# A change to a kernel

A Trainium2 kernel in raw Bass. Each change is traced through the code before it is run; then its result is given, and at the end why.

## The inputs

From the reference program:

~~~python
kernel_name = 'mk_perceiver_d1_seqx_r8_60ffd0'
~~~

The reference program's inputs, by name, type and shape:

~~~text
x: float32 [1, 128, 512]
ctx_4096: float32 [1, 2048, 512]
L0_xattn_Wq: float32 [1536, 512]
L0_xattn_Wk: float32 [384, 512]
L0_xattn_Wv: float32 [384, 512]
L0_xattn_Wo: float32 [512, 1536]
L0_attn_W_in: float32 [2048, 512]
L0_attn_conv_w: float32 [1024, 4]
L0_attn_conv_b: float32 [1024]
L0_attn_Wx: float32 [64, 1024]
L0_attn_dt_ln_w: float32 [32]
L0_attn_b_ln_w: float32 [16]
L0_attn_c_ln_w: float32 [16]
L0_attn_Wdt: float32 [1024, 32]
L0_attn_dt_bias: float32 [1024]
L0_attn_A: float32 [1024, 16]
L0_attn_D_param: float32 [1024]
L0_attn_W_out: float32 [512, 1024]
L0_ffn_gate_w: int32 [512, 1792]
L0_ffn_gate_z: int32 [4, 1792]
L0_ffn_gate_s: float32 [4, 1792]
L0_ffn_up_w: int32 [512, 1792]
L0_ffn_up_z: int32 [4, 1792]
L0_ffn_up_s: float32 [4, 1792]
L0_ffn_down_w: int32 [1792, 512]
L0_ffn_down_z: int32 [14, 512]
L0_ffn_down_s: float32 [14, 512]
~~~

## The kernel

This version passes the check below. Parts that the changes do not touch are left out, as marked.

~~~python
from contextlib import ExitStack
import concourse.bass as bass
from concourse import mybir
F32 = mybir.dt.float32
F32R = mybir.dt.float32r
I32 = mybir.dt.int32
ALU = mybir.AluOpType
ACT = mybir.ActivationFunctionType
AX_X = mybir.AxisListType.X
P = 128
T = 128
D = 512
KD = D // P
CTX = 2048
S = CTX + T
KV, G, HD = 4, 4, 96
HK = HD + 1
VW = HD + 2
CH = 256
NCH = 1 + CTX // CH
KT = S // P
NT = KV * KT
LAG = 4
NP = LAG + 1
DI = 1024
DT = DI // P
N = 16
R = 32
TAPS = 4
I = 1792
IT = I // P
GI = 4
ZC = 448
DVE_STEPS = ((2, 5, 8, 11, 14), (2, 5, 8, 11, 14), (2, 5, 8, 11, 14), (1, 3, 5, 7, 9, 11, 13, 15))
DT_B_C = ((0, R), (R, R + N), (R + N, R + 2 * N))
SCALE = float(HD) ** -0.5
LN_EPS = 1e-5
RMS_EPS = 1e-6
def chunk_cols(j):
    return (CTX, CTX + T) if j == 0 else ((j - 1) * CH, j * CH)
def build(nc, A, out):
    with ExitStack() as ctx:
        count = [0]
        def sem(name):
            return ctx.enter_context(nc.semaphore(name))
        def bank(name):
            return ctx.enter_context(nc.psum_tensor(name, [P, 512], F32))
        def at(offset, name, shape, dt=F32):
            with ExitStack() as hold:
                if offset:
                    count[0] += 1
                    hold.enter_context(nc.sbuf_tensor(f"skip{count[0]}", [P, offset // 4], F32))
                return hold.enter_context(nc.sbuf_tensor(name, shape, dt))
        class Row:
            def __init__(self, start):
                self.at = start
            def put(self, name, shape, dt=F32):
                n = 4
                for s in shape[1:]:
                    n *= s
                t = at(self.at, name, shape, dt)
                self.at += (n + 31) // 32 * 32
                return t
        fixed = Row(0)
        x_res = fixed.put("x_res", [P, D])
        x_n = fixed.put("x_n", [P, D])
        ident = fixed.put("ident", [P, P])
# ... lines 68 to 72 left out
        stats = fixed.put("stats", [P, 8])
        norm = fixed.put("norm", [P, 8])
# ... lines 75 to 84 left out
        KH = keys.put("KH", [HK, KV, S], F32R)
        kl_at = keys.at
        KL = keys.put("KL", [HK, KV, S], F32R)
        vh_at = keys.at
        VH = keys.put("VH", [P, KV, KT, VW], F32R)
        vl_at = keys.at
        VL = keys.put("VL", [P, KV, KT, VW], F32R)
        q_at = keys.at
        QH = keys.put("QH", [HK, KV, G * T], F32R)
        QL = keys.put("QL", [HK, KV, G * T], F32R)
        r_at = keys.at
        proj = Row(r_at)
        WKH, WKL, WVH, WVL = [proj.put(n, [P, KD, KV * HD], F32R) for n in ("WKH", "WKL", "WVH", "WVL")]
        HH = [proj.put(f"HH{i}", [P, KD, CH], F32R) for i in range(2)]
        HL = [proj.put(f"HL{i}", [P, KD, CH], F32R) for i in range(2)]
        c_raw = [proj.put(f"c_raw{i}", [P, KD, CH]) for i in range(2)]
        w_raw = [proj.put(f"w_raw{i}", [P, KD, KV * HD]) for i in range(2)]
        att = Row(r_at)
        PR = [att.put(f"PR{i}", [P, G * T]) for i in range(3)]
        PH = [att.put(f"PH{i}", [P, G * T], F32R) for i in range(NP)]
        PL = [att.put(f"PL{i}", [P, G * T], F32R) for i in range(NP)]
        WO = [att.put(f"WO{i}", [HD, G, D]) for i in range(2)]
# ... lines 107 to 110 left out
        ZB = D * 4
# ... lines 112 to 135 left out
        x_T = x_n[:, :].rearrange("p (k t) -> p k t", k=KD)
# ... lines 137 to 147 left out
        banks = [bank(f"bank{i}") for i in range(8)]
        aux = [[banks[4], banks[5]], [banks[6], banks[7]]]
        names = (
            "x_in wk_in wv_in wo_in0 wo_in1 wout_in winu_in wing_in wx_in par_in ctx_in0 ctx_in1 wq_in0 wq_in1 "
            "z_in0 z_in1 z_in2 wgate_in wup_in wdn_in out_done "
            "consts pads stat_ok rstd_ok xn_ok wk_split wv_split ctx_split wraw_free wq_free raw_free "
            "kv_filled kv_high kv_free aux_filled0 aux_filled1 aux_free0 aux_free1 q_high xT_copy xT_high tail_low "
            "proj_done q_ok max_ok negmax_ok s_filled exp_ok pl_pool pl_dve pv_ok head_done o_raw_ok sums_filled recip_ok x_acc ident_ok "
            "deq_sub deq_pool deq_dve x2T_tr x2T_ok u_filled g_filled conv_a conv_ok sil_a u_ok gsil_a gs_ok "
            "ssm_filled rms_ok spn_ok bc_split tr_filled dt_ok dt_one diag_ok delta_filled neg_ok nabs_ok dl_a delta_ok du_ok "
            "bb_filled bb_ok zero_ok dA_ok dBu_dve dBu_pool scan_ok yc_ok y_filled y2_ok y2_used x2_ok x3T_tr x3T_ok "
            "gu_filled fs_a h_part h_ok gu_free down_filled fin_ok act_seq dve_seq"
        ).split()
        q = {n: sem(n) for n in names}
# ... lines 162 to 165 left out
        def add_aux(item):
            aux_items.append(item)
# ... lines 168 to 191 left out
        for half in range(2):
            add_aux(("pr", KV - 1, half))
        aux_index = {it: i for i, it in enumerate(aux_items)}
        def aux_of(item):
            i = aux_index[item]
            return i % 2, i // 2
        def projected(h):
            pair, k = aux_of(("pr", h, 1))
            return aux_filled[pair], k + 1
        def piece(kind, g, c):
            if kind == "down":
                return w_dn[:, g, :] if g < IT - 1 else w_dnx[:, 0, :]
            return (w_gate if kind == "gate" else w_up)[:, g, c * ZC:(c + 1) * ZC]
        units = [u for h in range(KV) for u in units_of(h)]
        owner = [h for h in range(KV) for _ in units_of(h)]
        def zeros_at(u):
            return z_b[u % 3 if u % 3 < 2 else (2, 3, 3, 4)[owner[u]]]
        def scales_at(u):
            return s_b[u % 3 if u % 3 < 2 else (2, 3, 3, 4)[owner[u]]]
        def scaled(u):
            kinds = [units[i][0] == "down" for i in range(u + 1)]
            if kinds[-1]:
                return q["deq_dve"], sum(kinds)
            return q["deq_pool"], len(kinds) - sum(kinds)
        def deq_at(s):
            h, t = s // KT, s % KT
            return (1 + (t == KT - 1)) * int(h >= 1 and t >= 7) if h < KV else 0
        def on_dve(s):
            h, t = s // KT, s % KT
            return t in DVE_STEPS[h]
        def low_part(s):
            n = sum(on_dve(i) for i in range(s + 1))
            return (q["pl_dve"], n) if on_dve(s) else (q["pl_pool"], s + 1 - n)
        def u_bank(i):
            return banks[(0, 1, 6, 7)[i // 2]]
        def bcast(k):
            return ((B_b if k < 4 else C_b)[:, 4 * (k % 4):4 * (k % 4) + 4, :],
                    banks[(0, 1, 4, 5)[k % 4]][:, :].rearrange("p (i t) -> p i t", i=4))
        block = ctx.enter_context(nc.Block())
        @block.sync
        def _(sp_q):
            def load(dst, src, s):
                sp_q.dma_start(dst, src).then_inc(q[s], 16)
# ... lines 235 to 263 left out
            def load_unit():
                nonlocal unit
                if unit >= 3:
                    sp_q.wait_ge(*scaled(unit - 3))
                if zeros_at(unit) is z_b[4]:
                    sp_q.wait_ge(*projected(KV - 1))
                kind, g, c = units[unit]
                n = D if kind == "down" else ZC
                for dst, src in ((zeros_at(unit), A[kind + "_z"]), (scales_at(unit), A[kind + "_s"])):
                    load(dst[:, 0:n], src[g:g + 1, c * n:(c + 1) * n].to_broadcast([P, n]), f"z_in{unit % 3}")
                unit += 1
            for h in range(KV):
# ... lines 276 to 286 left out
                load(w_dn[:, lo:min(hi, IT - 1), :].bitcast(I32), A["down_w"][:, lo:min(hi, IT - 1), :], "wdn_in")
                if hi == IT:
                    load(w_dnx[:].bitcast(I32), A["down_w"][:, IT - 1:IT, :], "wdn_in")
                if h == KV - 2:
                    load(w_inu[:], A["w_in"][:, :, 0:DI], "winu_in")
                while unit < len(units) and owner[unit] == h:
                    load_unit()
                if h + 2 < KV:
                    sp_q.wait_ge(*projected(h))
                    load(WO[h % 2][:], A["wo"][:, (h + 2) * G:(h + 3) * G, :], f"wo_in{h % 2}")
# ... lines 297 to 300 left out
        def _(pool):
            pool.memset(ident[:], 0.0).then_inc(q["zero_ok"], 1)
            pool.memset(eps[:, 0:1], LN_EPS)
            pool.memset(eps[:, 1:2], RMS_EPS)
            pool.memset(neg_max[:], 0.0)
            pool.memset(one[:], 1.0)
            pool.wait_ge(q["zero_ok"], 1)
            pool.affine_select(out=ident[:], in_=ident[:], compare_op=ALU.not_equal, fill=1.0, base=0,
                               pattern=[[-1, P]], channel_multiplier=1).then_inc(q["consts"], 1)
# ... lines 310 to 327 left out
            def scale_unit():
                nonlocal unit
                kind, g, c = units[unit]
                if kind != "down":
                    pool.wait_ge(q["deq_sub"], unit + 1)
                    w = piece(kind, g, c)
                    pool.tensor_tensor(w, w, scales_at(unit)[:, 0:ZC], ALU.mult).then_inc(q["deq_pool"], 1)
                unit += 1
# ... lines 336 to 352 left out
            for i in range(1, DT):
                if i >= 3:
                    pool.wait_ge(q["y_filled"], i - 2)
                pool.tensor_tensor(dBu[i % 3][:], B_b[:], du[:, i:i + 1, :].to_broadcast([P, N, T]),
                                   ALU.mult).then_inc(q["dBu_pool"], 1)
        @block.scalar
        def _(act):
            def rstd(src, dst, e, scale=1.0):
                act.activation(dst, src, ACT.Ln, bias=e, scale=scale).then_inc(q["act_seq"], 1)
                seq[0] += 1
                act.wait_ge(q["act_seq"], seq[0])
                return act.activation(dst, dst, ACT.Exp, scale=-0.5)
            seq = [0]
            def chain(ins):
                ins.then_inc(q["act_seq"], 1)
                seq[0] += 1
                act.wait_ge(q["act_seq"], seq[0])
            act.preload_act_table_set("natural_log_exp_and_others")
            act.wait_ge(q["consts"], 1)
            act.wait_ge(q["stat_ok"], 1)
            rstd(stats[:, 7:8], norm[:, 0:1], eps[:, 0:1]).then_inc(q["rstd_ok"], 1)
            def evac_aux(item):
                pair, k = aux_of(item)
                act.wait_ge(aux_filled[pair], k + 1)
                src = aux[pair][0]
                if item[0] == "xT":
                    v = src[:, :].rearrange("p (k t) -> p k t", k=KD)
                    act.activation(x_nT[:], v, ACT.Copy).then_inc(q["xT_copy"], 1)
                    act.activation(HH[0][:, :, 0:T], v, ACT.Copy).then_inc(q["xT_high"], 1)
                elif item[0] == "q":
                    act.activation(QH[0:HD, item[1], :], src[0:HD, :], ACT.Copy).then_inc(q["q_high"], 1)
                elif item[0] == "nm":
                    act.activation(QH[HD:HK, item[1], :], src[HD:HK, :], ACT.Copy).then_inc(aux_free[pair], 1)
            evac_aux(("xT",))
            n = 0
            for j in range(NCH):
                lo, hi = chunk_cols(j)
                for part in range(kv_parts(j)):
                    act.wait_ge(q["kv_filled"], n + 1)
                    src = banks[n % 4]
                    if part < 2:
                        for dst, v in key_moves(KH, src, part, lo, hi):
                            last = act.activation(dst, v, ACT.Copy)
                        last.then_inc(q["kv_high"], 1)
                    else:
                        v = src[:, 0:KV * HD].rearrange("p (h d) -> p h d", h=KV)
                        act.activation(VH[:, :, lo // P + part - 2, 0:HD], v, ACT.Copy).then_inc(q["kv_high"], 1)
                    n += 1
                for item in pre[j]:
                    if item[0] in ("q", "nm"):
                        evac_aux(item)
            for s in range(NT + LAG):
# ... lines 405 to 415 left out
                if s >= LAG and (s - LAG) % KT == KT - 1:
                    hd = (s - LAG) // KT
                    act.wait_ge(q["head_done"], hd + 1)
                    if hd >= 1:
                        act.wait_ge(*projected(hd - 1))
                    act.activation(o_raw[:], banks[2][0:HK, :], ACT.Copy).then_inc(q["o_raw_ok"], 1)
                for item in step_extra[s]:
                    if item[0] == "nm":
# ... lines 424 to 427 left out
            last.then_inc(q["diag_ok"], 1)
            act.wait_ge(q["stat_ok"], 2)
            rstd(stats[:, 7:8], norm[:, 0:1], eps[:, 0:1]).then_inc(q["rstd_ok"], 1)
            act.wait_ge(q["x2T_tr"], 1)
            act.activation(x_T, banks[4][:, :].rearrange("p (k t) -> p k t", k=KD), ACT.Copy).then_inc(q["x2T_ok"], 1)
            def sigmoid(dst, src):
                chain(act.activation(dst, src, ACT.Exp, scale=-1.0))
                chain(act.activation(dst, dst, ACT.Ln, bias=1.0))
                return act.activation(dst, dst, ACT.Exp, scale=-1.0)
            for p in range(DT // 2):
                act.wait_ge(q["u_filled"], p + 1)
                for i in (2 * p, 2 * p + 1):
                    last = act.activation(u_c[:, i, :], u_bank(i)[:, (i % 2) * T:(i % 2 + 1) * T], ACT.Identity,
                                          bias=conv_b[:, i:i + 1], scale=conv_w[:, i, TAPS - 1:TAPS])
                last.then_inc(q["conv_a"], 1)
            def gate_sigmoid(half):
                act.wait_ge(q["g_filled"], half + 1)
                sigmoid(g_s[:, 4 * half:4 * half + 4, :],
                        banks[2 + half][:, :].rearrange("p (i t) -> p i t", i=4)).then_inc(q["gsil_a"], 1)
            for half in range(2):
                sl = slice(4 * half, 4 * half + 4)
                act.wait_ge(q["conv_ok"], 4 * (half + 1))
                sigmoid(sig[:, sl, :], u_c[:, sl, :]).then_inc(q["sil_a"], 1)
            gate_sigmoid(0)
            act.wait_ge(q["ssm_filled"], 1)
# ... lines 453 to 458 left out
            act.wait_ge(q["tr_filled"], 1)
            act.activation(dt_t[0:R, :], banks[5][0:R, 0:T], ACT.Copy).then_inc(q["dt_ok"], 1)
            gate_sigmoid(1)
            for half in range(2):
# ... lines 463 to 466 left out
            act.wait_ge(q["delta_ok"], 2)
            act.wait_ge(q["zero_ok"], 2)
            for i in range(DT):
                if i >= 2:
                    act.wait_ge(q["scan_ok"], i - 1)
                for m in range(N):
                    last = act.activation(dA[i % 2][:, m, 1:T], delta[:, i, 1:T], ACT.Exp, scale=a_par[:, i, m:m + 1])
                    if (m + 1) % (N // 2) == 0:
                        last.then_inc(q["dA_ok"], 1)
            act.wait_ge(q["stat_ok"], 3)
            rstd(stats[:, 7:8], norm[:, 0:1], eps[:, 0:1]).then_inc(q["rstd_ok"], 1)
            act.wait_ge(q["x3T_tr"], 1)
            act.activation(x_T, banks[4][:, :].rearrange("p (k t) -> p k t", k=KD), ACT.Copy).then_inc(q["x3T_ok"], 1)
            for m in range(ffn_groups()):
                n = min(GI, IT - GI * m) * T
                act.wait_ge(q["gu_filled"], m + 1)
# ... lines 483 to 486 left out
        def _(dve):
            seq = [0]
            def chain(ins):
                ins.then_inc(q["dve_seq"], 1)
                seq[0] += 1
                dve.wait_ge(q["dve_seq"], seq[0])
            def norm_rows(k):
                chain(dve.bn_stats(stats[:, 0:6], x_res[:]))
                dve.bn_aggr(stats[:, 6:8], stats[:, 0:6]).then_inc(q["stat_ok"], 1)
                dve.wait_ge(q["stat_ok"], k + 1)
                dve.wait_ge(q["rstd_ok"], k + 1)
                dve.tensor_scalar(x_n[:], x_res[:], stats[:, 6:7], norm[:, 0:1],
                                  ALU.subtract, ALU.mult).then_inc(q["xn_ok"], 1)
            dve.wait_ge(q["x_in"], 16)
            norm_rows(0)
            dve.wait_ge(q["consts"], 1)
            dve.tensor_copy(ident_r[:], ident[:]).then_inc(q["ident_ok"], 1)
            dve.wait_ge(q["wk_in"], 16)
            chain(dve.tensor_copy(WKH[:], w_raw[0][:]))
            dve.tensor_tensor(WKL[:], w_raw[0][:], WKH[:].bitcast(F32), ALU.subtract).then_inc(q["wk_split"], 1)
            pair, k = aux_of(("xT",))
            dve.wait_ge(q["xT_high"], 1)
            dve.tensor_tensor(HL[0][:, :, 0:T], aux[pair][0][:, :].rearrange("p (k t) -> p k t", k=KD),
                              HH[0][:, :, 0:T].bitcast(F32), ALU.subtract).then_inc(q["tail_low"], 1)
            dve.wait_ge(q["tail_low"], 1)
            dve.sem_inc(aux_free[pair], 1)
            dve.wait_ge(q["wk_split"], 1)
            dve.sem_inc(q["wraw_free"], 1)
            dve.wait_ge(q["wv_in"], 16)
            chain(dve.tensor_copy(WVH[:], w_raw[1][:]))
# ... lines 517 to 519 left out
            def take_aux(item):
                pair, k = aux_of(item)
                a, b = aux[pair]
                if item == ("pr", item[1], 0):
                    dve.wait_ge(q["sums_filled"], item[1] + 1)
                    dve.reciprocal(r_sum[:], banks[3][:, 0:G]).then_inc(q["recip_ok"], 1)
                    dve.wait_ge(q["recip_ok"], item[1] + 1)
                dve.wait_ge(aux_filled[pair], k + 1)
                if item[0] == "pr":
                    for m, bk in enumerate((a, b)):
                        dve.scalar_tensor_tensor(x_res[:], bk[:, :], r_sum[:, 2 * item[2] + m:2 * item[2] + m + 1],
                                                 x_res[:], ALU.mult, ALU.add).then_inc(q["x_acc"], 1)
                        dve.wait_ge(q["x_acc"], G * item[1] + 2 * item[2] + m + 1)
                    dve.sem_inc(aux_free[pair], 1)
                elif item[0] == "q":
                    h = item[1]
                    dve.wait_ge(q["q_high"], h + 1)
                    dve.tensor_tensor(QL[0:HD, h, :], a[0:HD, :], QH[0:HD, h, :].bitcast(F32),
                                      ALU.subtract).then_inc(aux_free[pair], 1)
                elif item[0] == "mx":
                    _, h, j = item
                    lo, hi = chunk_cols(j)
                    w = hi - lo
                    for m, bk in enumerate((a, b)):
                        last = dve.tensor_reduce(part_max[:, 2 * m:2 * m + 2, j],
                                                 bk[:, 0:2 * w].rearrange("p (g t) -> p g t", g=2), AX_X, ALU.max)
                    last.then_inc(aux_free[pair], 1)
                    if j == NCH - 1:
                        dve.wait_ge(aux_free[pair], k + 1)
                        dve.tensor_reduce(neg_max[:, HD + G * h:HD + G * (h + 1)], part_max[:], AX_X, ALU.max,
                                          negate=True).then_inc(q["max_ok"], 1)
                        dve.wait_ge(q["max_ok"], h + 1)
            unit = 0
            def take_bcast(k):
                dve.wait_ge(q["bb_filled"], k + 1)
                dst, src = bcast(k)
                dve.tensor_copy(dst, src).then_inc(q["bb_ok"], 1)
            def zero_unit():
                nonlocal unit
                kind, g, c = units[unit]
                h = owner[unit]
                loads = h + 1 if (kind, g) != ("down", IT - 1) else KV + 1
                dve.wait_ge(q[{"gate": "wgate_in", "up": "wup_in", "down": "wdn_in"}[kind]], 16 * loads)
                dve.wait_ge(q[f"z_in{unit % 3}"], 32 * (unit // 3 + 1))
                w = piece(kind, g, c)
                n = D if kind == "down" else ZC
                dve.tensor_tensor(w, w.bitcast(I32), zeros_at(unit)[:, 0:n], ALU.subtract).then_inc(q["deq_sub"], 1)
                if kind == "down":
                    dve.wait_ge(q["deq_sub"], unit + 1)
                    dve.tensor_tensor(w, w, scales_at(unit)[:], ALU.mult).then_inc(q["deq_dve"], 1)
                unit += 1
# ... lines 571 to 589 left out
            for s in range(NT + LAG):
                h, t = s // KT, s % KT
                if s < NT and on_dve(s):
# ... lines 593 to 595 left out
                    dve.tensor_tensor(PL[s % NP][:], PR[s % 3][:], PH[s % NP][:].bitcast(F32),
                                      ALU.subtract).then_inc(q["pl_dve"], 1)
                for item in step_extra[s]:
                    if item[0] in ("mx", "pr"):
# ... lines 600 to 602 left out
            take_aux(("pr", KV - 1, 0))
            take_aux(("pr", KV - 1, 1))
            norm_rows(1)
            for _ in range(3):
                zero_unit()
            dve.memset(dt_t[R:R + 1, :], 1.0).then_inc(q["dt_one"], 1)
            for p in range(DT // 2):
                dve.wait_ge(q["conv_a"], p + 1)
                former = seq[0]
                for shift in range(1, TAPS):
                    for i in (2 * p, 2 * p + 1):
# ... lines 614 to 622 left out
                            seq[0] += 1
                        else:
                            tap.then_inc(q["conv_ok"], 1)
            for half in range(2):
                sl = slice(4 * half, 4 * half + 4)
                dve.wait_ge(q["sil_a"], half + 1)
                dve.tensor_tensor(u_c[:, sl, :], u_c[:, sl, :], sig[:, sl, :], ALU.mult).then_inc(q["u_ok"], 1)
                zero_unit()
            dve.wait_ge(q["rms_ok"], 1)
            for a, (lo, hi) in enumerate(DT_B_C):
                dve.scalar_tensor_tensor(sp[:, lo:hi], banks[4][:, lo:hi], norm[:, 2 + a:3 + a], ln_b[:, lo:hi],
                                         ALU.mult, ALU.mult).then_inc(q["spn_ok"], 1)
            dve.wait_ge(q["spn_ok"], 3)
            chain(dve.tensor_copy(sp_h[:], sp[:, R:]))
            dve.tensor_tensor(sp_l[:], sp[:, R:], sp_h[:].bitcast(F32), ALU.subtract).then_inc(q["bc_split"], 1)
            for half in range(2):
                sl = slice(4 * half, 4 * half + 4)
                zero_unit()
                dve.wait_ge(q["delta_filled"], half + 1)
                z = banks[6 + half][:, :].rearrange("p (i t) -> p i t", i=4)
                dve.tensor_scalar(sig[:, sl, :], z, -1.0, None, ALU.mult).then_inc(q["neg_ok"], 1)
                dve.wait_ge(q["neg_ok"], half + 1)
                dve.tensor_tensor(sig[:, sl, :], sig[:, sl, :], z, ALU.min).then_inc(q["nabs_ok"], 1)
            take_bcast(0)
            zero_unit()
            for half in range(2):
                sl = slice(4 * half, 4 * half + 4)
                dve.wait_ge(q["dl_a"], half + 1)
                z = banks[6 + half][:, :].rearrange("p (i t) -> p i t", i=4)
                dve.scalar_tensor_tensor(delta[:, sl, :], z, 0.0, sig[:, sl, :], ALU.max, ALU.add).then_inc(q["delta_ok"], 1)
            for half in range(2):
                sl = slice(4 * half, 4 * half + 4)
                dve.wait_ge(q["delta_ok"], half + 1)
                dve.tensor_tensor(du[:, sl, :], delta[:, sl, :], u_c[:, sl, :], ALU.mult).then_inc(q["du_ok"], 1)
            for k in (1, 2, 3):
                take_bcast(k)
            dve.wait_ge(q["du_ok"], 1)
            dve.wait_ge(q["bb_ok"], 4)
            dve.tensor_tensor(dBu[0][:], B_b[:], du[:, 0:1, :].to_broadcast([P, N, T]),
                              ALU.mult).then_inc(q["dBu_dve"], 1)
            take_bcast(4)
            take_bcast(5)
            def gate_out(i):
                dve.wait_ge(q["y_filled"], i + 1)
                if i >= 2:
                    dve.wait_ge(q["y2_used"], i - 1)
                dve.tensor_tensor(y2[i % 2][:], banks[6 + i % 2][:, 0:T], g_s[:, i, :], ALU.mult).then_inc(q["y2_ok"], 1)
            def scan(i, part, parts):
                n = slice(part * N // parts, (part + 1) * N // parts)
                flat = dBu[i % 3][:, n, :].rearrange("p n t -> p (n t)")
                dve.wait_ge(q["dA_ok"], 2 * i + 2 * (part + 1) // parts)
                dve.tensor_tensor_scan(flat, dA[i % 2][:, n, :].rearrange("p n t -> p (n t)"), flat, 0.0,
                                       ALU.mult, ALU.add).then_inc(q["scan_ok"], 1)
            def times_c(i, part, parts):
                n = slice(part * N // parts, (part + 1) * N // parts)
                dve.wait_ge(q["scan_ok"], i + part + 1)
                dve.tensor_tensor(dBu[i % 3][:, n, :], dBu[i % 3][:, n, :], C_b[:, n, :], ALU.mult).then_inc(q["yc_ok"], 1)
# ... lines 680 to 686 left out
            for half in range(2):
                sl = slice(4 * half, 4 * half + 4)
                dve.tensor_tensor(g_s[:, sl, :], g_s[:, sl, :], banks[2 + half][:, :].rearrange("p (i t) -> p i t", i=4),
                                  ALU.mult).then_inc(q["gs_ok"], 1)
            dve.wait_ge(q["gs_ok"], 2)
            for i in range(1, DT - 1):
                dve.wait_ge(q["dBu_pool"], i)
                scan(i, 0, 1)
                times_c(i, 0, 1)
                gate_out(i - 1)
            dve.wait_ge(q["dBu_pool"], DT - 1)
            for part in range(2):
                scan(DT - 1, part, 2)
# ... lines 700 to 702 left out
            gate_out(DT - 1)
            dve.wait_ge(q["y2_used"], DT)
            chain(dve.tensor_tensor(x_res[:], banks[2][:, :], x_res[:], ALU.add))
            norm_rows(2)
            while unit < len(units):
                zero_unit()
            for m in range(ffn_groups()):
                n = min(GI, IT - GI * m) * T
# ... lines 711 to 713 left out
                dve.tensor_tensor(hs, banks[2 * (m % 2) + 1][:, 0:n], f_sig[m % 2][:, 0:n],
                                  ALU.mult).then_inc(q["h_part"], 1)
            dve.wait_ge(q["down_filled"], 1)
            dve.tensor_tensor(y_out[:], banks[5][:, :], x_res[:], ALU.add).then_inc(q["fin_ok"], 1)
        @block.tensor
        def _(pe):
            def mm3(dst, wh, wl, xh, xl, start, stop):
                pe.matmul(dst, wh, xh, start=start, stop=False)
                pe.matmul(dst, wh, xl, start=False, stop=False)
                return pe.matmul(dst, wl, xh, start=False, stop=stop)
            def start_aux(item):
                pair, k = aux_of(item)
                if k >= 1:
                    pe.wait_ge(aux_free[pair], k)
                a, b = aux[pair]
                if item[0] == "xT":
                    pe.wait_ge(q["xn_ok"], 1)
                    pe.wait_ge(q["consts"], 1)
                    for k4 in range(KD):
                        last = pe.transpose(a[:, k4 * T:(k4 + 1) * T], x_n[:, k4 * P:(k4 + 1) * P], ident[:])
                elif item[0] == "q":
                    h = item[1]
                    pe.wait_ge(q["xT_copy"], 1)
                    pe.wait_ge(q[f"wq_in{h % 2}"], 16 * (h // 2 + 1))
                    for g in range(G):
                        for k4 in range(KD):
                            last = pe.matmul(a[0:HD, g * T:(g + 1) * T], w_raw[h % 2][:, k4, g * HD:(g + 1) * HD],
                                             x_nT[:, k4, :], start=(k4 == 0), stop=(k4 == KD - 1))
                elif item[0] == "mx":
                    _, h, j = item
                    lo, hi = chunk_cols(j)
                    if h == 0:
                        pe.wait_ge(q["kv_high"], kv_items_upto(j - 1) + 1)
                    pe.wait_ge(q["q_high"], h + 1)
                    for g in range(G):
                        bk = (a, b)[g // 2]
                        w = hi - lo
                        last = pe.matmul(bk[:, (g % 2) * w:(g % 2 + 1) * w], QH[0:HD, h, g * T:(g + 1) * T],
                                         KH[0:HD, h, lo:hi], start=True, stop=True)
                elif item[0] == "nm":
                    h = item[1]
                    pe.wait_ge(q["max_ok"], h + 1)
                    for g in range(G):
                        c = G * h + g
                        last = pe.matmul(a[0:HK, g * T:(g + 1) * T], neg_max[:, c:c + HK], ident[:],
                                         start=True, stop=True)
                elif item[0] == "pr":
                    _, h, half = item
                    if half == 0:
                        pe.wait_ge(q["o_raw_ok"], h + 1)
                        pe.wait_ge(q[f"wo_in{h % 2}"], 16 * (h // 2 + 1))
                        if h >= 1:
                            pe.wait_ge(q["recip_ok"], h)
                        for g in range(G):
                            last = pe.matmul(banks[3][:, g:g + 1], o_raw[HD:HK, g * T:(g + 1) * T], one[HD:HK, :],
                                             start=True, stop=True)
                        last.then_inc(q["sums_filled"], 1)
                    for m, bk in enumerate((a, b)):
                        g = 2 * half + m
                        last = pe.matmul(bk[:, :], o_raw[0:HD, g * T:(g + 1) * T], WO[h % 2][:, g, :],
                                         start=True, stop=True)
                last.then_inc(aux_filled[pair], 1)
                if item[0] == "q" and item[1] + 2 < KV:
                    pe.wait_ge(aux_filled[pair], aux_of(item)[1] + 1)
                    pe.sem_inc(q["wq_free"], 1)
            start_aux(("xT",))
            pe.wait_ge(q["wk_split"], 1)
            n = 0
            for j in range(NCH):
                lo, hi = chunk_cols(j)
                w = hi - lo
                hh, hl = HH[j % 2], HL[j % 2]
                if j == 0:
                    pe.wait_ge(q["tail_low"], 1)
                else:
                    pe.wait_ge(q["ctx_split"], 2 * j)
                for part in range(kv_parts(j)):
                    if n >= 4:
                        pe.wait_ge(q["kv_free"], n - 3)
                    dst = banks[n % 4]
                    if part < 2:
                        for m in range(2 - part):
                            c = slice((2 * part + m) * P, (2 * part + m + 1) * P)
                            for k4 in range(KD):
                                last = mm3(dst[:, m * w:(m + 1) * w], WKH[:, k4, c], WKL[:, k4, c],
                                           hh[:, k4, 0:w], hl[:, k4, 0:w], k4 == 0, k4 == KD - 1)
                    else:
                        if n == 2:
                            pe.wait_ge(q["wv_split"], 1)
                        c = slice((part - 2) * P, (part - 1) * P)
                        for k4 in range(KD):
                            last = mm3(dst[:, 0:KV * HD], hh[:, k4, c], hl[:, k4, c],
                                       WVH[:, k4, :], WVL[:, k4, :], k4 == 0, k4 == KD - 1)
                    last.then_inc(q["kv_filled"], 1)
                    n += 1
                for item in pre[j]:
                    start_aux(item)
                    if j == NCH - 1 and item[0] == "q":
                        pair, k = aux_of(item)
                        pe.wait_ge(aux_filled[pair], k + 1)
                        pe.sem_inc(q["proj_done"], 1)
            pe.wait_ge(q["kv_free"], n)
            pe.wait_ge(q["pads"], 5)
            for s in range(NT + LAG):
# ... lines 818 to 840 left out
                        pe.sem_inc(q["head_done"], 1)
            start_aux(("pr", KV - 1, 0))
            start_aux(("pr", KV - 1, 1))
            def transposes(k, done):
                pe.wait_ge(q["xn_ok"], k + 1)
                for k4 in range(KD):
                    last = pe.transpose(banks[4][:, k4 * T:(k4 + 1) * T], x_n[:, k4 * P:(k4 + 1) * P], ident[:])
                last.then_inc(q[done], 1)
            transposes(1, "x2T_tr")
            pe.wait_ge(q["x2T_ok"], 1)
            pe.wait_ge(q["winu_in"], 16)
            for i in range(DT):
                for k4 in range(KD):
                    last = pe.matmul(u_bank(i)[:, (i % 2) * T:(i % 2 + 1) * T], w_inu[:, k4, i * P:(i + 1) * P],
                                     x_T[:, k4, :], start=(k4 == 0), stop=(k4 == KD - 1))
                if i % 2 == 1:
                    last.then_inc(q["u_filled"], 1)
            pe.wait_ge(q["wing_in"], 16)
            pe.wait_ge(q["wx_in"], 48)
            for i in range(DT):
# ... lines 861 to 863 left out
                if i % 4 == 3:
                    last.then_inc(q["g_filled"], 1)
                if i in (4, 5):
                    half = i - 4
                    pe.wait_ge(q["u_ok"], half + 1)
                    for m in range(4 * half, 4 * half + 4):
                        last = pe.matmul(banks[4][:, 0:R + 2 * N], u_c[:, m, :], w_x[:, m, :],
# ... lines 871 to 875 left out
            def broadcast(k):
                if k >= 4:
                    pe.wait_ge(q["bb_ok"], k - 3)
                for m in range(4):
                    n = 4 * k + m
                    dst = banks[(0, 1, 4, 5)[k % 4]][:, m * T:(m + 1) * T]
                    pe.matmul(dst, sp_h[:, n:n + 1].to_broadcast([P, P]), ident_r[:], start=True, stop=False)
                    last = pe.matmul(dst, sp_l[:, n:n + 1].to_broadcast([P, P]), ident_r[:], start=False, stop=True)
                last.then_inc(q["bb_filled"], 1)
# ... lines 885 to 895 left out
            def mamba_out(i):
                pe.wait_ge(q["y2_ok"], i + 1)
                if i == 0:
                    pe.wait_ge(q["gs_ok"], 2)
                    pe.wait_ge(q["wout_in"], 16)
                last = pe.matmul(banks[2][:, :], y2[i % 2][:], w_out[:, i, :], start=(i == 0), stop=(i == DT - 1))
                last.then_inc(q["y2_used"], 1)
            pe.wait_ge(q["delta_ok"], 2)
            pe.wait_ge(q["diag_ok"], 1)
            for i in range(DT):
# ... lines 906 to 909 left out
                for m in range(N):
                    if i == DT - 1 and m == N // 2:
                        pe.wait_ge(q["yc_ok"], DT + 1)
                    last = pe.matmul(banks[6 + i % 2][:, 0:T], ident[:], dBu[i % 3][:, m, :],
                                     start=False, stop=(m == N - 1))
                last.then_inc(q["y_filled"], 1)
                if i >= 1:
                    mamba_out(i - 1)
            mamba_out(DT - 1)
            def down(m):
                pe.wait_ge(q["h_part"], m + 1)
                pe.wait_ge(*scaled(units.index(("down", min(GI * m + GI, IT) - 1, 0))))
                for i in range(GI * m, min(GI * m + GI, IT)):
                    w = w_dn[:, i, :] if i < IT - 1 else w_dnx[:, 0, :]
                    last = pe.matmul(banks[5][:, :], h_T[:, i, :], w, start=(i == 0), stop=(i == IT - 1))
                if m == ffn_groups() - 1:
                    last.then_inc(q["down_filled"], 1)
            transposes(2, "x3T_tr")
            pe.wait_ge(q["x3T_ok"], 1)
            pe.wait_ge(*scaled(max(i for i, u in enumerate(units) if u[0] != "down")))
            for m in range(ffn_groups()):
                if m >= 2:
                    pe.wait_ge(q["h_part"], m - 1)
                for side, w in enumerate((w_gate, w_up)):
                    for c in range(min(GI, IT - GI * m)):
                        i = GI * m + c
                        for k4 in range(KD):
                            last = pe.matmul(banks[2 * (m % 2) + side][:, c * T:(c + 1) * T],
                                             w[:, k4, i * P:(i + 1) * P], x_T[:, k4, :],
                                             start=(k4 == 0), stop=(k4 == KD - 1))
                last.then_inc(q["gu_filled"], 1)
# ... lines 941 to 943 left out
def ffn_groups():
    return (IT + GI - 1) // GI
def kv_parts(j):
    return 3 if j == 0 else 2 + CH // P
def key_moves(dst, src, part, lo, hi):
    w = hi - lo
    if part == 0:
        moves = [(dst[0:HD, 0:2, lo:hi], src[0:HD, 0:2 * w].rearrange("p (h t) -> p h t", h=2))]
    else:
        moves = [(dst[0:HD, 2, lo:hi], src[0:HD, 0:w])]
    third = HD // (KV - 1)
    for m in range(2 - part):
        tile = 2 * part + m
        moves.append((dst[tile * third:(tile + 1) * third, KV - 1, lo:hi], src[HD:P, m * w:(m + 1) * w]))
    return moves
def kv_items_upto(j):
    return sum(kv_parts(i) for i in range(j + 1))
def down_tiles(h):
    lo = (h * KT * VW) // D
    hi = ((h + 1) * KT * VW) // D
    return lo, (IT if h == KV - 1 else hi)
def units_of(h):
    u = [(k, h, c) for k in ("gate", "up") for c in range(I // ZC)]
    lo, hi = down_tiles(h)
    return u + [("down", i, 0) for i in range(lo, hi)]
def kernel(**inputs):
# ... lines 970 to 972 left out
    def rows(a, parts=P):
        return np.ascontiguousarray(a.reshape(-1, parts, a.shape[-1]).transpose(1, 0, 2))
# ... lines 975 to 1007 left out
    for name, a in data.items():
        a = np.ascontiguousarray(a)
        arrays["in_" + name] = a
        aps[name] = nc.dram_tensor("in_" + name, a.shape, mybir.dt.from_np(a.dtype), kind="ExternalInput").ap()
    out = nc.dram_tensor("y", (T, D), F32, kind="ExternalOutput").ap()
# ... lines 1013 to 1016 left out
~~~

## The check

Each version is built for the chip and then run in the instruction-level simulator with its race detector on. The run must end, and the outputs must be finite and agree with the reference within bounds. A version can fail by a data race, a semaphore race, a deadlock, NaN or inf, wrong values, a read of memory that it has not written, or a refusal by the build. The simulator fills memory that was never written with NaN and refuses most reads of bytes that still belong to an earlier tile. The race detector takes semaphore waits and drains, with what follows from them, as order. Queue order serves between TensorE's matmuls and transposes, except in the row-tile case below; on another engine it does not order a compute instruction's write after an earlier compute instruction's read, whatever the distance. It also counts as data races, when nothing orders them, two engines on one PSUM bank and 32-partition quadrant, reads included; two matmuls from different row tiles of one tiling mode into one bank and quadrant; and two Pool instructions in which different Q7 cores both read or both write the same 16 partitions, the cores being counted from each operand's start partition. A wait on an engine's compute instruction covers its earlier compute instructions. Most reads of SBUF or PSUM bytes last written under another tensor's name are refused, padding included.

## Change 1, to the kernel above

~~~diff
--- before.py
+++ after.py
@@ -151,11 +151,11 @@
             "x_in wk_in wv_in wo_in0 wo_in1 wout_in winu_in wing_in wx_in par_in ctx_in0 ctx_in1 wq_in0 wq_in1 "
             "z_in0 z_in1 z_in2 wgate_in wup_in wdn_in out_done "
             "consts pads stat_ok rstd_ok xn_ok wk_split wv_split ctx_split wraw_free wq_free raw_free "
-            "kv_filled kv_high kv_free aux_filled0 aux_filled1 aux_free0 aux_free1 q_high xT_copy xT_high tail_low "
+            "kv_filled kv_high kv_free aux_filled0 aux_filled1 aux_free0 aux_free1 q_high xT_copy xT_high wk_high tail_low "
             "proj_done q_ok max_ok negmax_ok s_filled exp_ok pl_pool pl_dve pv_ok head_done o_raw_ok sums_filled recip_ok x_acc ident_ok "
-            "deq_sub deq_pool deq_dve x2T_tr x2T_ok u_filled g_filled conv_a conv_ok sil_a u_ok gsil_a gs_ok "
+            "deq_sub deq_pool deq_dve nT_filled nT_act nT_dve u_filled g_filled conv_a conv_ok sil_a u_ok gsil_a gs_ok "
             "ssm_filled rms_ok spn_ok bc_split tr_filled dt_ok dt_one diag_ok delta_filled neg_ok nabs_ok dl_a delta_ok du_ok "
-            "bb_filled bb_ok zero_ok dA_ok dBu_dve dBu_pool scan_ok yc_ok y_filled y2_ok y2_used x2_ok x3T_tr x3T_ok "
+            "bb_filled bb_ok zero_ok dA_ok dBu_dve dBu_pool scan_ok yc_ok y_filled y2_ok y2_used x2_ok "
             "gu_filled fs_a h_part h_ok gu_free down_filled fin_ok act_seq dve_seq"
         ).split()
         q = {n: sem(n) for n in names}
@@ -215,7 +215,7 @@
             return q["deq_pool"], len(kinds) - sum(kinds)
         def deq_at(s):
             h, t = s // KT, s % KT
-            return (1 + (t == KT - 1)) * int(h >= 1 and t >= 7) if h < KV else 0
+            return int(1 <= h < KV and 6 <= t < (KT if h < KV - 1 else 14))
         def on_dve(s):
             h, t = s // KT, s % KT
             return t in DVE_STEPS[h]
@@ -287,10 +287,10 @@
                 load(w_dn[:, lo:min(hi, IT - 1), :].bitcast(I32), A["down_w"][:, lo:min(hi, IT - 1), :], "wdn_in")
                 if hi == IT:
                     load(w_dnx[:].bitcast(I32), A["down_w"][:, IT - 1:IT, :], "wdn_in")
+                while unit < len(units) and owner[unit] == h:
+                    load_unit()
                 if h == KV - 2:
                     load(w_inu[:], A["w_in"][:, :, 0:DI], "winu_in")
-                while unit < len(units) and owner[unit] == h:
-                    load_unit()
                 if h + 2 < KV:
                     sp_q.wait_ge(*projected(h))
                     load(WO[h % 2][:], A["wo"][:, (h + 2) * G:(h + 3) * G, :], f"wo_in{h % 2}")
@@ -367,6 +367,10 @@
                 ins.then_inc(q["act_seq"], 1)
                 seq[0] += 1
                 act.wait_ge(q["act_seq"], seq[0])
+            def take_nT(k):
+                act.wait_ge(q["nT_filled"], 2 * k)
+                act.activation(x_T[:, 0:KD // 2, :], banks[4][:, 0:2 * T].rearrange("p (k t) -> p k t", k=2),
+                               ACT.Copy).then_inc(q["nT_act"], 1)
             act.preload_act_table_set("natural_log_exp_and_others")
             act.wait_ge(q["consts"], 1)
             act.wait_ge(q["stat_ok"], 1)
@@ -377,12 +381,17 @@
                 src = aux[pair][0]
                 if item[0] == "xT":
                     v = src[:, :].rearrange("p (k t) -> p k t", k=KD)
+                    act.activation(HH[0][:, :, 0:T], v, ACT.Copy).then_inc(q["xT_high"], 1)
+                    act.wait_ge(q["tail_low"], 1)
                     act.activation(x_nT[:], v, ACT.Copy).then_inc(q["xT_copy"], 1)
-                    act.activation(HH[0][:, :, 0:T], v, ACT.Copy).then_inc(q["xT_high"], 1)
                 elif item[0] == "q":
                     act.activation(QH[0:HD, item[1], :], src[0:HD, :], ACT.Copy).then_inc(q["q_high"], 1)
                 elif item[0] == "nm":
                     act.activation(QH[HD:HK, item[1], :], src[HD:HK, :], ACT.Copy).then_inc(aux_free[pair], 1)
+            act.wait_ge(q["wk_in"], 16)
+            for half in range(2):
+                k = slice(KD // 2 * half, KD // 2 * (half + 1))
+                act.activation(WKH[:, k, :], w_raw[0][:, k, :], ACT.Copy).then_inc(q["wk_high"], 1)
             evac_aux(("xT",))
             n = 0
             for j in range(NCH):
@@ -428,8 +437,7 @@
             last.then_inc(q["diag_ok"], 1)
             act.wait_ge(q["stat_ok"], 2)
             rstd(stats[:, 7:8], norm[:, 0:1], eps[:, 0:1]).then_inc(q["rstd_ok"], 1)
-            act.wait_ge(q["x2T_tr"], 1)
-            act.activation(x_T, banks[4][:, :].rearrange("p (k t) -> p k t", k=KD), ACT.Copy).then_inc(q["x2T_ok"], 1)
+            take_nT(1)
             def sigmoid(dst, src):
                 chain(act.activation(dst, src, ACT.Exp, scale=-1.0))
                 chain(act.activation(dst, dst, ACT.Ln, bias=1.0))
@@ -475,8 +483,7 @@
                         last.then_inc(q["dA_ok"], 1)
             act.wait_ge(q["stat_ok"], 3)
             rstd(stats[:, 7:8], norm[:, 0:1], eps[:, 0:1]).then_inc(q["rstd_ok"], 1)
-            act.wait_ge(q["x3T_tr"], 1)
-            act.activation(x_T, banks[4][:, :].rearrange("p (k t) -> p k t", k=KD), ACT.Copy).then_inc(q["x3T_ok"], 1)
+            take_nT(2)
             for m in range(ffn_groups()):
                 n = min(GI, IT - GI * m) * T
                 act.wait_ge(q["gu_filled"], m + 1)
@@ -495,22 +502,32 @@
                 dve.bn_aggr(stats[:, 6:8], stats[:, 0:6]).then_inc(q["stat_ok"], 1)
                 dve.wait_ge(q["stat_ok"], k + 1)
                 dve.wait_ge(q["rstd_ok"], k + 1)
-                dve.tensor_scalar(x_n[:], x_res[:], stats[:, 6:7], norm[:, 0:1],
-                                  ALU.subtract, ALU.mult).then_inc(q["xn_ok"], 1)
+                for half in range(2):
+                    c = slice(half * D // 2, (half + 1) * D // 2)
+                    dve.tensor_scalar(x_n[:, c], x_res[:, c], stats[:, 6:7], norm[:, 0:1],
+                                      ALU.subtract, ALU.mult).then_inc(q["xn_ok"], 1)
+            def take_nT(k):
+                dve.wait_ge(q["nT_filled"], 2 * k)
+                dve.tensor_copy(x_T[:, KD // 2:, :], banks[5][:, 0:2 * T].rearrange("p (k t) -> p k t",
+                                                                                    k=2)).then_inc(q["nT_dve"], 1)
             dve.wait_ge(q["x_in"], 16)
             norm_rows(0)
             dve.wait_ge(q["consts"], 1)
             dve.tensor_copy(ident_r[:], ident[:]).then_inc(q["ident_ok"], 1)
-            dve.wait_ge(q["wk_in"], 16)
-            chain(dve.tensor_copy(WKH[:], w_raw[0][:]))
-            dve.tensor_tensor(WKL[:], w_raw[0][:], WKH[:].bitcast(F32), ALU.subtract).then_inc(q["wk_split"], 1)
+            def wk_low(half):
+                k = slice(KD // 2 * half, KD // 2 * (half + 1))
+                dve.wait_ge(q["wk_high"], half + 1)
+                dve.tensor_tensor(WKL[:, k, :], w_raw[0][:, k, :], WKH[:, k, :].bitcast(F32),
+                                  ALU.subtract).then_inc(q["wk_split"], 1)
+            wk_low(0)
             pair, k = aux_of(("xT",))
             dve.wait_ge(q["xT_high"], 1)
             dve.tensor_tensor(HL[0][:, :, 0:T], aux[pair][0][:, :].rearrange("p (k t) -> p k t", k=KD),
                               HH[0][:, :, 0:T].bitcast(F32), ALU.subtract).then_inc(q["tail_low"], 1)
             dve.wait_ge(q["tail_low"], 1)
             dve.sem_inc(aux_free[pair], 1)
-            dve.wait_ge(q["wk_split"], 1)
+            wk_low(1)
+            dve.wait_ge(q["wk_split"], 2)
             dve.sem_inc(q["wraw_free"], 1)
             dve.wait_ge(q["wv_in"], 16)
             chain(dve.tensor_copy(WVH[:], w_raw[1][:]))
@@ -603,7 +620,8 @@
             take_aux(("pr", KV - 1, 0))
             take_aux(("pr", KV - 1, 1))
             norm_rows(1)
-            for _ in range(3):
+            take_nT(1)
+            while units[unit][0] == "down":
                 zero_unit()
             dve.memset(dt_t[R:R + 1, :], 1.0).then_inc(q["dt_one"], 1)
             for p in range(DT // 2):
@@ -623,11 +641,13 @@
                             seq[0] += 1
                         else:
                             tap.then_inc(q["conv_ok"], 1)
+            zero_unit()
             for half in range(2):
                 sl = slice(4 * half, 4 * half + 4)
                 dve.wait_ge(q["sil_a"], half + 1)
                 dve.tensor_tensor(u_c[:, sl, :], u_c[:, sl, :], sig[:, sl, :], ALU.mult).then_inc(q["u_ok"], 1)
                 zero_unit()
+            zero_unit()
             dve.wait_ge(q["rms_ok"], 1)
             for a, (lo, hi) in enumerate(DT_B_C):
                 dve.scalar_tensor_tensor(sp[:, lo:hi], banks[4][:, lo:hi], norm[:, 2 + a:3 + a], ln_b[:, lo:hi],
@@ -644,6 +664,7 @@
                 dve.wait_ge(q["neg_ok"], half + 1)
                 dve.tensor_tensor(sig[:, sl, :], sig[:, sl, :], z, ALU.min).then_inc(q["nabs_ok"], 1)
             take_bcast(0)
+            zero_unit()
             zero_unit()
             for half in range(2):
                 sl = slice(4 * half, 4 * half + 4)
@@ -704,6 +725,7 @@
             dve.wait_ge(q["y2_used"], DT)
             chain(dve.tensor_tensor(x_res[:], banks[2][:, :], x_res[:], ALU.add))
             norm_rows(2)
+            take_nT(2)
             while unit < len(units):
                 zero_unit()
             for m in range(ffn_groups()):
@@ -727,9 +749,9 @@
                     pe.wait_ge(aux_free[pair], k)
                 a, b = aux[pair]
                 if item[0] == "xT":
-                    pe.wait_ge(q["xn_ok"], 1)
                     pe.wait_ge(q["consts"], 1)
                     for k4 in range(KD):
+                        pe.wait_ge(q["xn_ok"], 1 + k4 // 2)
                         last = pe.transpose(a[:, k4 * T:(k4 + 1) * T], x_n[:, k4 * P:(k4 + 1) * P], ident[:])
                 elif item[0] == "q":
                     h = item[1]
@@ -777,7 +799,6 @@
                     pe.wait_ge(aux_filled[pair], aux_of(item)[1] + 1)
                     pe.sem_inc(q["wq_free"], 1)
             start_aux(("xT",))
-            pe.wait_ge(q["wk_split"], 1)
             n = 0
             for j in range(NCH):
                 lo, hi = chunk_cols(j)
@@ -795,6 +816,8 @@
                         for m in range(2 - part):
                             c = slice((2 * part + m) * P, (2 * part + m + 1) * P)
                             for k4 in range(KD):
+                                if j == 0:
+                                    pe.wait_ge(q["wk_split"], 1 + k4 // 2)
                                 last = mm3(dst[:, m * w:(m + 1) * w], WKH[:, k4, c], WKL[:, k4, c],
                                            hh[:, k4, 0:w], hl[:, k4, 0:w], k4 == 0, k4 == KD - 1)
                     else:
@@ -841,16 +864,21 @@
                         pe.sem_inc(q["head_done"], 1)
             start_aux(("pr", KV - 1, 0))
             start_aux(("pr", KV - 1, 1))
-            def transposes(k, done):
-                pe.wait_ge(q["xn_ok"], k + 1)
+            def transposes(k):
                 for k4 in range(KD):
-                    last = pe.transpose(banks[4][:, k4 * T:(k4 + 1) * T], x_n[:, k4 * P:(k4 + 1) * P], ident[:])
-                last.then_inc(q[done], 1)
-            transposes(1, "x2T_tr")
-            pe.wait_ge(q["x2T_ok"], 1)
+                    pe.wait_ge(q["xn_ok"], 2 * k + 1 + k4 // 2)
+                    last = pe.transpose(banks[4 + k4 // 2][:, k4 % 2 * T:(k4 % 2 + 1) * T],
+                                        x_n[:, k4 * P:(k4 + 1) * P], ident[:])
+                    if k4 % 2 == 1:
+                        last.then_inc(q["nT_filled"], 1)
+            def half_ready(k, k4):
+                pe.wait_ge(q[("nT_act", "nT_dve")[k4 // 2]], k)
+            transposes(1)
             pe.wait_ge(q["winu_in"], 16)
             for i in range(DT):
                 for k4 in range(KD):
+                    if i == 0:
+                        half_ready(1, k4)
                     last = pe.matmul(u_bank(i)[:, (i % 2) * T:(i % 2 + 1) * T], w_inu[:, k4, i * P:(i + 1) * P],
                                      x_T[:, k4, :], start=(k4 == 0), stop=(k4 == KD - 1))
                 if i % 2 == 1:
@@ -924,8 +952,7 @@
                     last = pe.matmul(banks[5][:, :], h_T[:, i, :], w, start=(i == 0), stop=(i == IT - 1))
                 if m == ffn_groups() - 1:
                     last.then_inc(q["down_filled"], 1)
-            transposes(2, "x3T_tr")
-            pe.wait_ge(q["x3T_ok"], 1)
+            transposes(2)
             pe.wait_ge(*scaled(max(i for i, u in enumerate(units) if u[0] != "down")))
             for m in range(ffn_groups()):
                 if m >= 2:
@@ -934,6 +961,8 @@
                     for c in range(min(GI, IT - GI * m)):
                         i = GI * m + c
                         for k4 in range(KD):
+                            if m == side == c == 0:
+                                half_ready(2, k4)
                             last = pe.matmul(banks[2 * (m % 2) + side][:, c * T:(c + 1) * T],
                                              w[:, k4, i * P:(i + 1) * P], x_T[:, k4, :],
                                              start=(k4 == 0), stop=(k4 == KD - 1))
~~~

### Trace

1. Hunks in order:
 - Names: `wk_high`, `nT_filled`, `nT_act`, `nT_dve` added; the four `x2T_*`/`x3T_*` names removed.
 - `deq_at`: the steps at which units are dequantized.
 - SP: the `w_inu` load moves behind the unit loads.
 - ACT: `take_nT` (bank 4 to `x_T[:, 0:2]`); `HH[0]` now before `x_nT`, with a `tail_low` wait between; `WKH` written by ACT in halves.
 - DVE: `x_n` in halves (two `xn_ok`); `take_nT` (bank 5 to `x_T[:, 2:]`); `wk_low` halves around the tail split; `zero_unit` calls moved.
 - PE: per-half waits on `xn_ok` and `wk_split`; `transposes` over banks 4 and 5; `half_ready`.

2. Do the `xn_ok` counts still match? Each `norm_rows` adds 2, giving totals 2, 4, 6. The first transposes wait 1, 1, 2, 2. `transposes(k)` waits `2 * k + 1 + k4 // 2`: 3, 3, 4, 4 for k=1 and 5, 5, 6, 6 for k=2. All increments come from DVE in order, and each column half matches the k4 pair. The counts agree.

3. Does `x_T` overwrite `x_n` before it is transposed? `x_T` is a view of `x_n`. `nT_filled` rises after k4=1 and k4=3. ACT and DVE both wait `2 * k`, that is 2 then 4, so all four transposes have read. ACT writes columns 0:256 and DVE 256:512, which are disjoint. No conflict.

4. Consumers: for i=0, k4=0,1 waits `nT_act` ≥ 1 and k4=2,3 waits `nT_dve` ≥ 1; later matmuls follow on the PE queue. In the FFN, `m == side == c == 0` chains as intended, with both counts at 2. Good.

5. Is bank 5 free for the new transposes? At k=1 its last readers are the `pr` reads on DVE, before `norm_rows(1)`; `xn_ok` ≥ 3 covers them. At k=2 the earlier readers are DVE's `take_nT(1)`, the bank-5 broadcasts (DVE) and ACT's `dt_t` copy, on which the DVE chain depends before `norm_rows(2)`. Afterwards PE has passed `nT_dve`, and `down(0)` also waits `h_part` ≥ 1, later on DVE than `take_nT(2)`. ACT reads bank 4 while DVE reads bank 5: different banks, which the Trainium skill's PSUM page says do not collide. No conflict.

6. `WKH` halves: ACT waits `wk_in` 16, then increments `wk_high` twice. `wk_low(half)` waits half+1 and writes `WKL`, counting `wk_split` 1 and 2. PE at j=0 waits 1, 1, 2, 2 per k4, before each `mm3`; this also covers ACT's `WKH` by way of DVE. `wraw_free` follows `wk_split` ≥ 2, so both engines have finished with `w_raw[0]`. An ACT copy from F32 into F32R already serves `HH`, so the operand is legal. One `chain` goes away, but `seq` counts itself.

7. Circular start? DVE's `wk_low(0)` needs ACT's `wk_high` 1, which needs only the DMA and the first rstd. ACT then waits for the transposes, which need `xn_ok`, given before `wk_low`. ACT's `tail_low` wait needs DVE after `xT_high`, already given. `wk_low(1)` needs `wk_high` 2, earlier on ACT. No cycle.

8. The removed cover: formerly `xT_high` followed the `x_nT` copy, so `aux_free` meant ACT had left the bank. Now DVE does `dve.sem_inc(aux_free[pair], 1)` while ACT may still read bank 4 into `x_nT`. Can PE overwrite it? A `q` item waits `xT_copy` ≥ 1; a `mx` item waits `q_high`, later on ACT than that copy; `nm` waits `max_ok`, after `mx`; `pr` needs `o_raw_ok`, later on ACT. Every kind of next item orders PE after the copy. ACT's second read also follows `tail_low`, so it does not meet DVE's read. This closes, on `pe.wait_ge(q["xT_copy"], 1)`.

9. Unit counts: KT=17; down tiles are 0-2, 3-5, 6-8, 9-13, so owners have 11, 11, 11, 13 units, 46 in all. New `deq_at`: h=1 and h=2 give t=6..16, 11 each; h=3 gives t=6..13, 8. That is 30. The `while` after `norm_rows(1)` takes 30, 31, 32 (downs 6 to 8) and stops at gate unit 33. Then 33 after conv, 34 and 35 in the u loop, 36, then 37 and 38 in the delta loop, 39 and 40 after `take_bcast(0)`. The tail takes 41..45. The earlier version also had 41 done there, so all gate and up pieces still precede the FFN.

10. Can SP and DVE lock? Unit 32's load waits `scaled(29)`, reached at h=3, t=13, and `w_inu` follows. PE needs `winu_in` only after attention, so that is met. Unit 33's load waits `scaled(30)`, done on DVE before conv; unit 36 waits `scaled(33)`, which Pool does after DVE's subtract; unit 40 waits `scaled(37)`, from the first delta half. Unit 45 waits `scaled(42)`, in the tail as before. By the `scaled` waits each needed load is behind an earlier unit; the loads into `z_b[4]` also wait `projected(KV - 1)`, which PE meets after attention.

11. Earlier start at t=6: unit 0 needs the first head's weight loads. Head 0's last PV step is s=20, h=1, t=3, ahead of t=6. The exact SP waits and the step placement are left out, as are Pool's calls to `scale_unit`.

12. Unit 32 uses `z_b[3]`, `s_b[3]`, and is now consumed after `norm_rows(1)` instead of inside the loop. Could post-attention data overlay these buffers? Their addresses are left out, so the printed lines show no overlap; the fact that owner 3 uses `z_b[4]` leaves some doubt. `w_inu` was formerly loaded before these unit loads, so it does not overlay them.

13. DVE reuse: norm halves read `x_res`, whose next writes come after `y2_used` or after PE-derived waits; `norm[:, 0:1]` is rewritten after `stat_ok`, which covers DVE's earlier reads. Closed.

14. No printed line yields a fault. The riskiest new access is ACT's late read of bank 4 into `x_nT`, closed by the `xT_copy` and `q_high` waits; the residual risk is the longer life of `z_b[3]`. The forecast is that the version passes.

Verdict before the run: it passes the check (chance of passing: 75 in 100).

### Result

The version passed the check.

## Why change 1 passed

A near version failed with a data race:

~~~text
PsumBankConflict: PSUM bank conflict (core 0): DVE READ(bank4) and the earlier Activation READ(bank4) both use PSUM bank 4, partitions 0-31, and nothing orders them: the earlier instruction is Activation instruction #6 and engine DVE is only synchronized with Activation instructions through #5.
Prior Instruction I-557 : ACT Activation out=[dt.float32@x_nT_set:[[512, 128], [1, 512]]] in=[dt.float32@bank4_set:[[512, 128], [1, 512]], 0, 1, 0] func=ActivationFunctionType.Copy  update:S[xT_copy]++1
[cut]
~~~

From that version to this one:

~~~diff
--- before.py
+++ after.py
@@ -383,4 +383,5 @@
                     v = src[:, :].rearrange("p (k t) -> p k t", k=KD)
                     act.activation(HH[0][:, :, 0:T], v, ACT.Copy).then_inc(q["xT_high"], 1)
+                    act.wait_ge(q["tail_low"], 1)
                     act.activation(x_nT[:], v, ACT.Copy).then_inc(q["xT_copy"], 1)
                 elif item[0] == "q":
~~~

The split point is bank 4, which both ACT and DVE read for the first transpose. In the passing kernel ACT copied into `x_nT` first, and `xT_high` came on the later `HH[0]` copy. DVE's `dve.wait_ge(q["xT_high"], 1)` therefore covered both ACT reads. The change puts the `HH[0]` copy first, so `xT_high` no longer covers the `x_nT` copy.

The near version lacked `act.wait_ge(q["tail_low"], 1)`. Its message names "Activation instruction #6", the copy that updates `xT_copy`, and says DVE is synchronized only through #5. Counting from the printed ACT code, two rstd activations, two `WKH` halves and the `HH[0]` copy make five. The DVE read is likely the `HL[0]` subtraction, which increments `tail_low`.

With the wait, ACT starts its second read only after that subtraction completes. The rule stands in the check's text and in the message, and the Trainium skill's PSUM page agrees: two engines on one bank and quadrant collide, reads against reads included.

DVE now frees the bank while ACT may still read it. A next `q` item is held by `pe.wait_ge(q["xT_copy"], 1)`, and the `mx`, `nm` and `pr` items by waits that follow later ACT work.

On a chip. No chip run of this version is shown, and a pass in the simulator leaves that open.

The trace in hindsight. Step 8 decided it: it saw that `xT_high` had lost its cover and closed the DVE conflict with "ACT's second read also follows `tail_low`". Step 14 names the same read but credits only the `xT_copy` and `q_high` waits, which guard PE's later write; the near version failed on the other half.

Recounted: 11, 11, 11 and 13 units make 46; the new `deq_at` gives 30; 41 are done before the tail in both versions (33 + 3 + 2 + 2 + 1 before).

Steps 11 and 12 rested on left-out lines: Pool's calls, step placement and buffer addresses. The pass settles, for the simulator, the doubt over the longer life of `z_b[3]` and the start at t=6.

To carry over. When two reads of one PSUM bank on an engine are reordered, check which of them the semaphore increment now covers, and find the wait that keeps the uncovered read apart from another engine's read of that bank.
